# A change to a kernel

A Trainium2 kernel in raw Bass. Each change is traced through the code before it is run; then its result is given, and at the end why.

## The inputs

The reference program's inputs, by name, type and shape:

~~~text
L0_attn_hidden_states: float32 [16, 512, 256]
L0_attn_qkv_w: float32 [768, 256]
L0_attn_q_norm_w: float32 [256]
L0_attn_k_norm_w: float32 [256]
L0_attn_lr_proj_w: float32 [12, 256]
L0_attn_lr_proj_b: float32 [12]
L0_attn_w0: float32 [4, 128, 64]
L0_attn_w1: float32 [4, 64, 128]
L0_attn_w2: float32 [4, 128, 64]
L0_ffn_centroids: float32 [16, 256]
L0_ffn_expert_biases: float32 [16]
L0_ffn_Wr: float32 [16, 256, 256]
L0_ffn_br: float32 [16, 256]
L0_ffn_Ws: float32 [2, 256, 256]
L0_ffn_bs: float32 [2, 256]
L1_attn_gamma: float32 [256]
L1_attn_w_qkv: float32 [256, 3072]
L1_attn_w_out: float32 [1024, 256]
L1_ffn_weight: float32 [256, 256]
L1_ffn_alpha: float32 [1]
L1_ffn_bias: float32 [256]
~~~

## The kernel

This version passes the check below. Parts that the changes do not touch are left out, as marked.

~~~python
from contextlib import ExitStack
import concourse.bass as bass
from concourse import mybir
F32 = mybir.dt.float32
F32R = mybir.dt.float32r
ALU = mybir.AluOpType
ACT = mybir.ActivationFunctionType
AX = mybir.AxisListType
P = 128
D = 256
KD = D // P
NE = 16
NS = 2
FH, FD, FM = 4, 64, 128
H, DH = 16, 64
S = 512
TB = S // P
HP = H // 2
U = 2
GU = TB // U
TOP = 2
class Step:
    def __init__(self, reg, scale, const):
        self.reg, self.scale, self.const = reg, scale, const
    def __add__(self, d):
        return Step(self.reg, self.scale, self.const + d)
    def slot(self, ring):
        assert self.reg is None or self.scale % ring == 0
        return self.const % ring
    def within(self, lo, hi):
        return True if self.reg is not None else lo <= self.const < hi
    def times(self, per, k=0):
        base = per * self.const + k
        return base if self.reg is None else self.reg * (self.scale * per) + base
def after(eng, sem, per, step, k):
    value = step.times(per, k)
    if step.reg is not None:
        assert step.scale * per + per * step.const + k > 0
        eng.wait_ge(sem, value)
    elif value > 0:
# ... lines 41 to 50 stand in the diff
            return ctx.enter_context(nc.sbuf_tensor(name, shape, dt))
        self.place = sb("place", [P, TOP, tiles], mybir.dt.uint32)
        self.place_f = sb("place_f", [P, TOP, tiles])
        self.step = sb("step", [P, NE])
        self.share = [sb(f"share{k}", [P, tiles]) for k in range(TOP)]
        self.ident = sb("ident_f", [P, P])
        self.ident_r = sb("ident_r", [P, P], F32R)
        self.wtern = sb("wtern", [P, KD, D])
        self.alpha_bc = sb("alpha_bc", [P, 1])
        self.table = sb("table", [1, 2 * 2 * P], mybir.dt.uint32)
class Ahead:
    RING = 6
    def __init__(self, nc, ctx, io, part):
        self.acc = ctx.enter_context(nc.sbuf_tensor("acc_s", [P, self.RING, U, D], F32))
        self.x = ctx.enter_context(nc.sbuf_tensor("x_s", [P, self.RING, U, D], F32))
        self.a_in = [ctx.enter_context(nc.semaphore(f"a_in{i}_s")) for i in range(self.RING)]
        self.part = part
        self.x_dram = io["x"].rearrange("(u t p) d -> u p t d", t=U, p=P)
    def load(self, sp, u):
        g, half = u // GU, u % GU * U * P
# ... lines 71 to 84 stand in the diff
            return ctx.enter_context(nc.sbuf_tensor(f"{name}_a", shape, dt))
        def sem(name):
            return ctx.enter_context(nc.semaphore(f"{name}_a"))
        def bank(name, n=1):
            return ctx.enter_context(nc.psum_tensor(f"{name}_a", [P, n, 512], F32))
# ... lines 90 to 103 left out
        before = sb("before", [P, P], F32R)
# ... lines 105 to 126 left out
        qn, acc = ahead.x[:, 0:2], ahead.x[:, 2:4]
# ... lines 128 to 144 left out
        psT = bank("psT")
        psQ = bank("psQ")
# ... lines 147 to 152 stand in the diff
        (const_in, const_pool, const_dve, w1_act, wr_act, wr_dve, tern_dve, tern_pe, ln_dve, ln_pool, ln_act, t_pe,
         t_act, r_pe, r_act, r_dve, z_pool, zs_dve, zq_dve, q_pe, q_act, g_pe, g_act, g_dve, b_pe, b_act,
         rt_dve, rt_act, c_pe, tb_dve, ends_in) = map(sem, (
             "const_in", "const_pool", "const_dve", "w1_act", "wr_act", "wr_dve", "tern_dve", "tern_pe", "ln_dve", "ln_pool",
# ... lines 157 to 164 left out
        def halves(ap):
            return ap.rearrange("(k p) n -> p k n", p=P)
        def weights_of_experts(c):
            return slice(None), c // 8, slice(c % 8 * NE * D // 8, (c % 8 + 1) * NE * D // 8)
# ... lines 169 to 171 left out
        def _(sp):
# ... lines 173 to 195 left out
            for v in steps:
# ... lines 197 to 200 left out
                if v == NU - 1:
                    sp.wait_ge(tb_dve, 1)
                    for h in range(2):
                        at = nc.values_load_multi_w_load_instructions(
                            ends_u[0:1, h * 8:(h + 1) * 8], engines=[mybir.EngineType.SP], min_val=0, max_val=NE * region - P,
                            skip_runtime_bounds_check_because="an end is a region's base and a count of at most N rows", bass_reorder=False)[1]
                        for e in range(8):
                            sp.dma_start(rows[bass.ds(at[e], P), :], zeros[:]).then_inc(ends_in, 16)
                    sp.wait_ge(tb_dve, 13)
                    for k in range(2):
                        sp.dma_start(kept.table[0:1, k * 2 * P:(k + 1) * 2 * P].rearrange("a (p h) -> a p h", p=P),
                                     jobs_u[:, k]).then_inc(ends_in, 16)
                if 0 <= u < NU:
                    need(sp, b_act, 1, u, 1)
# ... lines 215 to 224 stand in the diff
            for r in range(2):
                sp.wait_ge(stored[r], 16 * (NU // 2))
        @block.gpsimd
        def _(g):
            own = [0]
            def const(ins):
                ins.then_inc(const_pool, 1)
# ... lines 232 to 280 left out
        def _(a):
# ... lines 282 to 289 left out
            for v in steps:
# ... lines 291 to 323 left out
                if v % 2 == 1 and 0 <= (v + 5) // 2 < GN:
                    g = (v + 5) // 2
                    need(a, ln_dve, 9, g, 9)
                    if g >= XN:
                        a.wait_ge(sent[g % XN], 16 * TOP * TB * (g // XN))
                        need(a, t_pe, 1, GU * (g - XN) + GU - 1, 1)
                    for t in range(TB):
                        a.activation(xn[:, g % XN, t], x[:, g % XR, t], ACT.Identity, bias=rstd[:, g % 2, 2, t:t + 1],
                                     scale=rstd[:, g % 2, 1, t:t + 1]).then_inc(ln_act, 1)
                q = (v + 2) // 2
                if v % 2 == 0 and 0 <= q < GN:
                    need(a, rt_dve, ROUTE, q, 2)
# ... lines 336 to 345 stand in the diff
            own = [0]
            def chain(ins):
# ... lines 348 to 422 left out
            def make_tables():
# ... lines 424 to 434 left out
                v.tensor_reduce(jobs_f[:, 0], upto[:, 0], AX.X, ALU.add).then_inc(tb_dve, 1)
                v.tensor_tensor(upto[:, 1], upto[:, 0], in_tiles(tiles_f[:, 0], 2), ALU.mult).then_inc(tb_dve, 1)
                last[0] += 2
                v.wait_ge(tb_dve, last[0])
                v.tensor_scalar(jobs_u[:, 0], jobs_f[:, 0], float(NE - 1), float(D), ALU.min, ALU.mult)
                tables(v.tensor_reduce(jobs_f[:, 1], upto[:, 1], AX.X, ALU.add))
                tables(v.scalar_tensor_tensor(out=jobs_f[:, 2], in0=jobs_f[:, 0], scalar=float(region), in1=jcol[:, 2:4],
# ... lines 442 to 457 stand in the diff
                    need(v, z_pool, 2, f1, 2)
                    root = roots[:, f1 % 4]
                    v.scalar_tensor_tensor(out=qs[:, f1 % 4, 0], in0=root[:, :, FH:FH + 1].to_broadcast([P, U, FH]),
                                           scalar=1e-5, in1=root[:, :, 0:FH], op0=ALU.mult, op1=ALU.add).then_inc(zq_dve, 1)
# ... lines 462 to 469 left out
                if 0 <= f3 < NU:
# ... lines 471 to 473 left out
                    at = f3 % GU * U
                    v.tensor_tensor(qw[:, f3 % 3], psR[:, :, 0:D], in_tiles(qw_bc[:], U), ALU.mult).then_inc(r_dve, 1)
                    v.tensor_tensor(score[:, f3 // GU % 2, at:at + U], psR[:, :, D:D + NE], in_tiles(ebias_bc[:], U),
                                    ALU.add).then_inc(r_dve, 1)
                if s % 2 == 1 and 0 <= (s + 1) // 2 < GN:
# ... lines 479 to 486 stand in the diff
                    g = (s + 5) // 2
                    need(v, ln_pool, 2, g, 2)
                    v.scalar_tensor_tensor(out=rstd[:, g % 2, 2], in0=mv[:, g % 2, :, 0], scalar=-1.0, in1=rstd[:, g % 2, 1],
                                           op0=ALU.mult, op1=ALU.mult).then_inc(ln_dve, 1)
                if 0 <= f3 < NU:
                    need(v, r_act, 3, f3, 3)
                    v.tensor_reduce(sums[:, f3 % 4, :, 0:FH], z2[:, f3 % 2].rearrange("p t (h d) -> p t h d", h=FH), AX.X,
                                    ALU.add).then_inc(zs_dve, 1)
# ... lines 495 to 508 left out
                if s == -6:
                    v.wait_ge(const_pool, POOL_CONST)
                    for to, of in ((before[:], masks[:, 0]), (behind[:], masks[:, 1]), (every[:], masks[:, 2]),
                                   (kept.ident_r[:], kept.ident[:]), (rank_up[:], counts_i[:, 0:NE]),
                                   (ebase[:], counts_i[:, NE:2 * NE]), (jcol[:], counts_i[:, 2 * NE:2 * NE + 4])):
                        v.tensor_copy(to, of).then_inc(const_dve, 1)
                    v.wait_ge(const_dve, 7)
                if s == -5:
                    rest_of_weights()
                if s == -3:
# ... lines 519 to 525 stand in the diff
            def hidden(u, p):
                c = 2 * u + p
# ... lines 528 to 538 left out
            for v in steps:
# ... lines 540 to 591 left out
                if 0 <= u < NU:
# ... lines 593 to 603 left out
                    first = (2 * (u - m) + m) % 8
                    for j in range(2):
                        mm = pe.matmul(psB[j * FD:(j + 1) * FD, 0], w1[:, 2 * m + j], th[:, first:first + 3:2, j], start=False, stop=True,
                                       skip_group_check=True)
                    mm.then_inc(b_pe, 1)
# ... lines 609 to 615 stand in the diff
        def sem(name):
            return ctx.enter_context(nc.semaphore(f"{name}_e"))
# ... lines 618 to 624 stand in the diff
        shift = sb("shift", list(kept.place_f.shape))
        moved = sb("moved", list(kept.place_f.shape))
        psT = bank("psT", 2)
        psY = bank("psY", 3)
        x_in = [sem(f"x_in{i}") for i in range(XS)]
        y_out = [sem(f"y_out{i}") for i in range(4)]
        place_pool, t_pe, t_act, t_dve, y_pe, y_dve = map(sem, (
            "place_pool", "t_pe", "t_act", "t_dve", "y_pe", "y_dve"))
        PAIRS = jobs // U
        def flat(ap):
            return ap.rearrange("p a b c -> p (a b c)")
        block = ctx.enter_context(nc.Block())
        GROUP = 8
        class Offsets:
            def __init__(self, engine, first, most):
                self.engine, self.first, self.most, self.held = engine, first, most, {}
            def load(self, g):
                n = min(GROUP, jobs - g * GROUP)
                if n > 0 and g not in self.held:
                    at = self.first + g * GROUP
                    self.held[g] = nc.values_load_multi_w_load_instructions(
                        kept.table[0:1, at:at + n], engines=[self.engine], min_val=0, max_val=self.most,
                        skip_runtime_bounds_check_because="the tables are made from counts and clamped on the chip", bass_reorder=False)[1]
# ... lines 648 to 655 left out
        def _(sp):
            source = Offsets(mybir.EngineType.SP, 2 * P, rows.shape[0] - P)
            def load(j):
                if j < jobs:
                    source.ahead(j)
                    need(sp, t_pe, 1, (j - XS) // U, 1)
                    sp.dma_start(xs[:, j % XS].bitcast(F32), rows[bass.ds(source[j], P), :]).then_inc(x_in[j % XS], 16)
            for j in range(5 * U):
                load(j)
            for n in range(PAIRS):
                for t in range(U):
# ... lines 667 to 672 stand in the diff
                sp.wait_ge(y_out[r], 16 * len(range(r, PAIRS, 4)))
        @block.gpsimd
        def _(g):
            g.tensor_copy(moved[:], kept.place_f[:]).then_inc(place_pool, 1)
            for e in range(1, NE):
                g.tensor_scalar(shift[:], kept.place_f[:], float(e * region), kept.step[:, e - 1:e], ALU.is_ge,
                                ALU.mult).then_inc(place_pool, 1)
                g.wait_ge(place_pool, 2 * e)
                g.tensor_tensor(moved[:], moved[:], shift[:], ALU.add).then_inc(place_pool, 1)
# ... lines 682 to 707 left out
        def _(pe):
# ... lines 709 to 723 left out
            for n in range(PAIRS):
# ... lines 725 to 728 left out
                for t in range(U):
                    j = n * U + t
                    at = weights[j]
                    out = psY[:, n % 3, t * D:(t + 1) * D]
                    for k in range(KD):
                        left = [part[:, n % 2, t, k] for part in xt]
                        right = [part[:, k, bass.ds(at, D)] for part in wr]
                        pe.matmul(out, left[0], right[0], start=(k == 0), stop=False)
# ... lines 737 to 743 stand in the diff
    LEAST = 1e-12 * float(D) ** -0.5
    with ExitStack() as ctx:
        def sb(name, shape, dt=F32):
            return ctx.enter_context(nc.sbuf_tensor(f"{name}_s", shape, dt))
        def sem(name):
            return ctx.enter_context(nc.semaphore(f"{name}_s"))
        def bank(name, n=1):
            return ctx.enter_context(nc.psum_tensor(f"{name}_s", [P, n, 512], F32))
# ... lines 752 to 758 stand in the diff
        root = sb("root", [P, 2, 2, W])
        newton = sb("newton", [P, 3, 2, W])
# ... lines 761 to 763 left out
        base = sb("base", [P, 2, U, D])
        psA = bank("psA", 4)
        psT = bank("psT", 2)
        psF = bank("psF", 2)
# ... lines 768 to 775 stand in the diff
            return ap.rearrange("p a b c -> p (a b c)")
        def factor(u, i, t):
# ... lines 778 to 781 left out
        def _(sp):
            def load(u):
                if u < NU:
                    need(sp, s_dve, SD, u - AR, 4)
                    ahead.load(sp, u)
            def base_rows(u):
                if u >= 0:
# ... lines 789 to 794 stand in the diff
                load(u + AR)
                b, t = u // GU, u % GU * U
                need(sp, t_act, 1, u, 1)
                for i in range(U):
# ... lines 799 to 810 stand in the diff
                    sp.dma_start(early.xT[1][:].bitcast(F32), xT_dram[0]).then_inc(early.xt_in, 16)
            base_rows(NU - 2)
            base_rows(NU - 1)
            for r in range(2):
                sp.wait_ge(stored[r], 32 * (NU // 2))
                sp.wait_ge(based[r], 16 * (NU // 2))
        @block.gpsimd
        def _(g):
            def gather(u):
                need(g, s_dve, SD, u - YR, 4)
                for t in range(U):
                    n = u * U + t
                    for k in range(TOP):
                        g.indirect_dma_start(out=y[:, u % YR, t, k], out_offset=None, in_=results[:, :],
                                             in_offset=bass.IndirectOffsetOnAxis(ap=kept.place[:, k, n:n + 1], axis=0)
# ... lines 826 to 833 stand in the diff
                        need(a, f_dve, FC, w - 1, FC)
                        need(a, t_pe, 1, u - 2, 1)
                        for t in range(U):
                            a.activation(xr[:, u % 2, t], x1[:, u % XR, t], ACT.Identity, bias=factor(u, SHIFT, t),
                                         scale=factor(u, SCALE, t)).then_inc(x_act, 1)
                for u in range(2 * w - 2, 2 * w):
                    if u >= 0:
# ... lines 841 to 844 left out
                        a.activation(flat(xrt[:, u % 2]), psT[:, u % 2], ACT.Copy).then_inc(t_act, 1)
                if w < NW:
                    need(a, v_dve, 1, w, 1)
# ... lines 848 to 858 stand in the diff
                    if u >= 2:
                        v.wait_ge(based[u % 2], 16 * (u // 2))
                    for t in range(U):
                        v.scalar_tensor_tensor(out=base[:, u % 2, t], in0=psF[:, u % 2, t * D:(t + 1) * D], scalar=factor(u, GAIN, t),
                                               in1=x1[:, u % XR, t], op0=ALU.mult, op1=ALU.add).then_inc(o_dve, 1)
# ... lines 864 to 890 left out
            def factors(w):
# ... lines 892 to 908 left out
                v.scalar_tensor_tensor(out=f[:, SHIFT], in0=mv[:, w % 2, :, 0], scalar=-1.0, in1=f[:, SCALE],
                                       op0=ALU.mult, op1=ALU.mult).then_inc(f_dve, 1)
            for w in range(NW + 2):
# ... lines 912 to 914 left out
                finish(2 * w - 4)
                gathered(2 * w + 1)
# ... lines 917 to 922 stand in the diff
                if u < NU:
                    pe.wait_ge(a_in[u % AR], 32 * (u // AR + 1))
                    need(pe, s_dve, SD, u - 4, 2)
                    for t in range(U):
                        pe.matmul(psA[:, u % 4, t * D:(t + 1) * D], kept.ident[:], x[:, u % AR, t], start=True, stop=False,
                                  skip_group_check=True)
                        for m in range(KD):
                            at = (t * KD + m) * P
# ... lines 931 to 933 left out
            def turn(u):
                need(pe, x_act, U, u, U)
                need(pe, t_act, 1, u - 2, 1)
                for t in range(U):
                    for k in range(KD):
                        at = (t * KD + k) * P
# ... lines 940 to 958 left out
def phase_b(nc, io, xT_dram, base_dram, early):
    B = base_dram.shape[0]
# ... lines 961 to 963 left out
    with ExitStack() as ctx:
        def sb(name, shape, dt=F32):
            return ctx.enter_context(nc.sbuf_tensor(f"{name}_b", shape, dt))
        def sem(name):
            return ctx.enter_context(nc.semaphore(f"{name}_b"))
# ... lines 969 to 976 stand in the diff
        qB = sb("qB", [P, 4, S], F32R)
        top, low_half = slice(0, DH), slice(DH, 2 * DH)
        pf = sb("pf", [P, 2, 2, S])
        pp = [sb(f"pp_{p}", [P, 2, 2, S], F32R) for p in ("hi", "lo")]
        vals = [sb("vals_hi", [P, TB, H, DH + 1], F32R), sb("vals_lo", [P, TB, H, DH], F32R)]
        outs = early.outs
        inverse = sb("inverse", [P, 2, S])
        otf = sb("otf", [P, S])
        spread = sb("spread", [P, 2, 2, TB])
        ot = [sb(f"ot_{p}", [P, HP, S], F32R) for p in ("hi", "lo")]
        xT, xt_in = early.xT, early.xt_in
        acc = sb("acc", [P, TB, D])
        ident = sb("ident", [P, P], F32R)
# ... lines 990 to 1009 stand in the diff
        out_st = [sem(f"out_st{t}") for t in range(TB)]
# ... lines 1011 to 1030 stand in the diff
            return ap.rearrange("p (h d) -> p h d", h=HP)
        UNITS = {0: ("V", 0, 3), 1: ("O", -1, 2), 2: ("O", -1, 3), 3: ("V", 0, 4), 4: ("V", 0, 5),
                 5: ("V", 0, 6), 6: ("V", 0, 7), 7: ("O", -1, 4), 8: ("O", -1, 5), 9: ("O", -1, 6),
# ... lines 1034 to 1039 left out
        def unit(g):
            kind, d, number = UNITS[g.const % H]
# ... lines 1042 to 1055 left out
        def for_steps(eng, step):
            for g in range(-3, H):
                step(Step(None, H, g))
            if B > 2:
                with eng.Fori(1, B - 1) as it:
                    for h in range(H):
                        step(Step(it, H, h))
            for g in range(H * (B - 1), NH + 11):
# ... lines 1064 to 1071 stand in the diff
                after(sp, out_st[t], 16, b + -1, 16)
                sp.dma_start(acc[:, t], base_dram[b.times(1), :, t, :]).then_inc(base_in[t], 16)
            def spread_sums(g):
                m = g + -1
                if m.within(0, NH):
                    j, pair = m.const % 2, pair_at(m, 0)
                    row, r = (1 - j) * DH, pair.slot(2)
                    after(sp, nm_act, 4, pair, 2 * j + 1)
# ... lines 1080 to 1089 stand in the diff
                    two = slice(2 * p.slot(2), 2 * p.slot(2) + 2)
                    after(sp, kq_act, 4, p, 2)
                    sp.dma_start(kA[DH:2 * DH, two].bitcast(F32), kA[0:DH, two].bitcast(F32)).then_inc(dup_k, 16)
# ... lines 1093 to 1103 left out
                if g.const % 2 == 1:
                    if done.within(0, NP):
# ... lines 1106 to 1110 left out
                        for j in range(2):
                            sp.dma_start(inverse[j * DH:(j + 1) * DH, r],
                                         inverse_dram[r, j].partition_broadcast(DH)).then_inc(inv_in, 16)
                    spread_sums(g)
                def last_unit(g):
# ... lines 1116 to 1122 stand in the diff
                if b is not None:
                    after(sp, o_dve, 8, b, TB + t + 1)
                    sp.dma_start(out_dram[b.times(1), t], acc[:, t]).then_inc(out_st[t], 16)
# ... lines 1126 to 1132 left out
        def _(pool):
# ... lines 1134 to 1142 left out
            def step(g):
# ... lines 1144 to 1157 left out
                if g.const % 2 == 0 and p.within(0, NP):
# ... lines 1159 to 1161 left out
                    pool.tensor_tensor(otf[:], outs[:, p.slot(2)], inverse[:, p.slot(2)], ALU.mult).then_inc(nm_pool, 1)
                if g.within(0, NH):
                    low(1)
# ... lines 1165 to 1180 stand in the diff
            def step(g):
                def exp(c):
                    after(a, st_pe, 2, g, c + 1)
                    after(a, pl_pool, 2, g + -1, c + 1)
                    a.activation(pf[:, c], psS[:], ACT.Exp).then_inc(exp_act, 1)
                def high():
                    after(a, exp_act, 2, g, 1)
                    after(a, pv_pe, 2, g + -1, 1)
                    a.activation(pp[0][:, 0], pf[:, 0], ACT.Copy).then_inc(ph_act, 1)
                def values_high():
                    if unit(g) is not None and unit(g)[0] == "V":
                        kind, b, number = unit(g)
                        half, t = number // TB, number % TB
                        after(a, v_pe, 8, b, number + 1)
                        after(a, pv_pe, 2, Step(b.reg, H, (b.const - 1) * H + half * 8 + 7), 2)
                        if number == 0 and b.reg is None and b.const == 0:
# ... lines 1197 to 1204 stand in the diff
                if p is not None:
                    after(a, kq_pe, 2, p, 1)
# ... lines 1207 to 1227 left out
                if g.const % 2 == 0 and done.within(0, NP):
# ... lines 1229 to 1231 left out
                    else:
                        after(a, o_pe, 8, batch(g + -4), 1)
                        if done.slot(HP) >= HP - KD and batch(g).within(0, B):
                            after(a, xl_dve, KD, batch(g), KD)
                    a.activation(ot[0][:, done.slot(HP)], otf[:], ACT.Copy).then_inc(ot_act, 1)
                values_high()
# ... lines 1238 to 1270 stand in the diff
            def step(g):
                p = q_unit(g)
                def low(dst, hi, j, k, scale):
                    slot = 2 * p.slot(2) + j
                    after(v, kq_act, 4, p, k)
                    v.scalar_tensor_tensor(out=dst(slot), in0=psX[j * DH:(j + 1) * DH, 0], scalar=scale,
                                           in1=hi[0:DH, slot].bitcast(F32), op0=ALU.mult,
                                           op1=ALU.subtract).then_inc(kq_dve, 1)
# ... lines 1279 to 1316 left out
                if unit(g) is not None:
# ... lines 1318 to 1323 left out
                    else:
# ... lines 1325 to 1329 left out
                        v.tensor_tensor(acc[:, t], psY[:, 0, 0:D], acc[:, t], ALU.add).then_inc(o_dve, 1)
# ... lines 1331 to 1335 left out
                if g.const % 2 == 1 and done.within(0, NP):
                    for j in range(2):
# ... lines 1338 to 1351 stand in the diff
        @block.tensor
        def _(pe):
            def three(out, left, right, start, stop):
                (lh, ll), (rh, rl) = left, right
                pe.matmul(out, lh, rh, start=start, stop=False)
                pe.matmul(out, lh, rl, start=False, stop=False)
# ... lines 1358 to 1373 stand in the diff
                    after(pe, kq_dve, 4, p + -1, 4)
                else:
                    after(pe, kq_dve, 4, p, 2)
                for k in range(KD):
                    cols = slice(first, first + P)
                    mm = three(psX[:, 0], (wqkv[0][:, k, cols], wqkv[1][:, k, cols]),
                               (xT[0][:, k], xT[1][:, k]), k == 0, k == KD - 1)
                mm.then_inc(kq_pe, 1)
# ... lines 1382 to 1422 left out
            def shared(g):
                if unit(g) is not None:
                    kind, b, number = unit(g)
                    half, t = number // TB, number % TB
                    if former(g) is not None:
# ... lines 1428 to 1435 stand in the diff
                        for k in range(KD):
                            mm = three(psY[:, 0], (xT[0][:, k, rows], xT[1][:, k, rows]),
                                       (wqkv[0][:, k, cols], wqkv[1][:, k, cols]), k == 0, k == KD - 1)
# ... lines 1439 to 1445 left out
            def step(g):
                here, n, m = g.within(0, NH), g + 1, g + -1
                first = g.reg is None and g.const == -3
# ... lines 1449 to 1476 left out
def two_layers(nc, **io):
    N = io["x"].shape[0]
    B = N // S
    region = N + P
    jobs = 2 * ((TOP * N + NE * (P - 1)) // P // 2 + 1)
    spare = jobs - TOP * N // P
    rows = nc.dram_tensor("rows_dram", [NE * region + spare * P, D], F32, kind="Internal").ap()
    results = nc.dram_tensor("results_dram", [jobs * P, D], F32, kind="Internal").ap()
    part = nc.dram_tensor("part_dram", [N // P // U, P, U, D], F32, kind="Internal").ap()
    xT = nc.dram_tensor("xT_dram", [B, P, KD, S], F32, kind="Internal").ap()
    base = nc.dram_tensor("base_dram", [B, P, TB, D], F32, kind="Internal").ap()
    with ExitStack() as ctx:
        early = Early(nc, ctx)
# ... lines 1490 to 1503 stand in the diff
    a = {k: np.asarray(v) for k, v in i.items()}
    return {
# ... lines 1506 to 1527 left out
    shape = inputs["L0_attn_hidden_states"].shape
    nc = bacc.Bacc("TRN2", target_bir_lowering=False, num_devices=1, dynamic_dma_scratch_size=8192)
    arrays, io = {}, {}
# ... lines 1531 to 1533 left out
        io[name] = nc.dram_tensor(f"{name}_dram", value.shape, mybir.dt.from_np(value.dtype), kind="ExternalInput").ap()
# ... lines 1535 to 1538 left out
~~~

## The check

Each version is built for the chip and then run in the instruction-level simulator with its race detector on. The run must end, and the outputs must be finite and agree with the reference within bounds. A version can fail by a data race, a semaphore race, a deadlock, NaN or inf, wrong values, a read of memory that it has not written, or a refusal by the build. The simulator fills memory that was never written with NaN and refuses most reads of bytes that still belong to an earlier tile.

## Change 1, to the kernel above

~~~diff
--- before.py
+++ after.py
@@ -41,10 +41,16 @@
         eng.wait_ge(sem, value)
 class Early:
     def __init__(self, nc, ctx):
+        self.halves = [ctx.enter_context(nc.sbuf_tensor(f"w_{p}", [P, KD * NE * D], F32R)) for p in ("hi", "lo")]
+        n, m = KD * 3 * H * DH, HP * D
+        assert n + m == KD * NE * D
+        self.wqkv = [w[:, 0:n].rearrange("p (k n) -> p k n", k=KD) for w in self.halves]
+        self.wout = [w[:, n:n + m].rearrange("p (q n) -> p q n", q=HP) for w in self.halves]
         self.xT = [ctx.enter_context(nc.sbuf_tensor(f"xT_{p}", [P, KD, S], F32R)) for p in ("hi", "lo")]
         self.outs = ctx.enter_context(nc.sbuf_tensor("outs", [P, 2, S], F32))
         self.gamma1 = ctx.enter_context(nc.sbuf_tensor("gamma1", [P, KD], F32))
-        self.xt_in, self.k_in, self.gamma_in = [ctx.enter_context(nc.semaphore(n)) for n in ("xt_in", "k_in", "gamma_in")]
+        self.xt_in, self.gamma_in, self.xh_act, self.xl_dve = [
+            ctx.enter_context(nc.semaphore(n)) for n in ("xt_in", "gamma_in", "xh_act", "xl_dve")]
 class Kept:
     def __init__(self, nc, ctx, tiles, jobs):
         def sb(name, shape, dt=F32):
@@ -71,14 +77,33 @@
         sp.dma_start(self.acc[:, u % self.RING], self.part[g * GU:(g + 1) * GU].rearrange("m p a b -> p m (a b)")[:, :, half:half + U * P]
                      ).then_inc(self.a_in[u % self.RING], 16)
         sp.dma_start(self.x[:, u % self.RING], self.x_dram[u]).then_inc(self.a_in[u % self.RING], 16)
+class Second:
+    def __init__(self, nc, ctx, io, early):
+        self.raw = ctx.enter_context(nc.sbuf_tensor("w_raw", [P, 2 * NE * D], F32))
+        self.w_in = [ctx.enter_context(nc.semaphore(f"w_in{i}")) for i in range(2)]
+        n, m = 3 * H * DH, HP * D
+        self.sources = [(slice(k * n, (k + 1) * n), io["w_qkv"][k * P:(k + 1) * P, :]) for k in range(KD)]
+        self.sources.append((slice(KD * n, KD * n + m), io["w_out"].rearrange("(q p) n -> p q n", p=P)))
+        self.pieces = []
+        for j in range(3 * H * DH // S):
+            for k in range(KD):
+                at = slice(k * n + j * S, k * n + (j + 1) * S)
+                self.pieces.append((self.raw[:, at], [w[:, k, j * S:(j + 1) * S] for w in early.wqkv], k))
+        for j in range(HP * D // S):
+            at = slice(KD * n + j * S, KD * n + (j + 1) * S)
+            self.pieces.append((self.raw[:, at].rearrange("p (q n) -> p q n", n=D), [w[:, 2 * j:2 * j + 2] for w in early.wout], None))
+    def load(self, sp, i):
+        at, source = self.sources[i]
+        to = self.raw[:, at] if i < KD else self.raw[:, at].rearrange("p (q n) -> p q n", n=D)
+        sp.dma_start(to, source).then_inc(self.w_in[min(i, KD) // KD], 16)
 def need(eng, sem, per, n, k):
     if per * n + k > 0 and n >= 0:
         eng.wait_ge(sem, per * n + k)
-def route(nc, io, rows, part, region, jobs, kept, ahead, raw, wr_hi, bias_bc, raw_in):
+def route(nc, io, rows, part, region, jobs, kept, ahead, wr, raw, bias_bc):
     x_dram = io["x"].rearrange("(g t p) d -> g p t d", t=TB, p=P)
     GN = x_dram.shape[0]
     NU = GN * GU
-    XR, XN, XT = 3, 5, 8
+    XR, XN, XT, RW = 3, 5, 8, 2
     spare = rows.shape[0] - NE * region
     with ExitStack() as ctx:
         def sb(name, shape, dt=F32):
@@ -147,6 +172,7 @@
         psB = bank("psB")
         psC = bank("psC")
         small_in = [sem(f"small_in{i}") for i in range(7)]
+        raw_in = [sem(f"raw_in{i}") for i in range(RW)]
         x_in = [sem(f"x_in{i}") for i in range(XR)]
         stored = [sem(f"stored{i}") for i in range(2)]
         sent = [sem(f"sent{i}") for i in range(XN)]
@@ -215,10 +241,12 @@
                     sp.dma_start(part[u], acc[:, u % 2]).then_inc(stored[u % 2], 16)
                 if v % 2 == 0 and v >= -4:
                     load_x((v + 4) // 2 + XR)
-                if v >= 0 and v < 16:
-                    k, q = v // 8, v % 8
+                c = v - 1
+                if 0 <= c < 16:
+                    k, q = c // 8, c % 8
                     cols = slice(q * NE * D // 8, (q + 1) * NE * D // 8)
-                    sp.dma_start(raw[:, k, cols], io["wr_t"][k * P:(k + 1) * P, cols]).then_inc(raw_in, 16)
+                    need(sp, wr_dve, 1, c - RW, 1)
+                    sp.dma_start(raw[:, c % RW], io["wr_t"][k * P:(k + 1) * P, cols]).then_inc(raw_in[c % RW], 16)
             for r in range(XN):
                 sp.wait_ge(sent[r], 16 * TOP * TB * len(range(r, GN, XN)))
             sp.wait_ge(ends_in, 16 * (NE + spare // P + 2 + 1))
@@ -336,10 +364,10 @@
                     a.activation(expo[:, q % 2], expo[:, q % 2], ACT.Exp).then_inc(rt_act, 1)
                 if v == -5:
                     rest_of_weights()
-                if 4 <= v < 20:
-                    at = weights_of_experts(v - 4)
-                    a.wait_ge(raw_in, 16 * (v - 3))
-                    a.activation(wr_hi[at], raw[at], ACT.Copy).then_inc(wr_act, 1)
+                c = v - 2
+                if 0 <= c < 16:
+                    a.wait_ge(raw_in[c % RW], 16 * (c // RW + 1))
+                    a.activation(wr[0][weights_of_experts(c)], raw[:, c % RW], ACT.Copy).then_inc(wr_act, 1)
         @block.vector
         def _(v_):
             v = v_
@@ -442,16 +470,16 @@
                                               op0=ALU.mult, op1=ALU.add))
                 v.scalar_tensor_tensor(out=jobs_u[:, 1], in0=jobs_f[:, 1], scalar=-float(P), in1=jobs_f[:, 2],
                                        op0=ALU.mult, op1=ALU.add).then_inc(tb_dve, 1)
-            def weights_low(first, end):
-                for c in range(first, end):
+            def weights_low(c):
+                if 0 <= c < 16:
                     at = weights_of_experts(c)
                     v.wait_ge(wr_act, c + 1)
-                    v.tensor_tensor(raw[at].bitcast(F32R), raw[at], wr_hi[at].bitcast(F32), ALU.subtract).then_inc(wr_dve, 1)
+                    v.tensor_tensor(wr[1][at], raw[:, c % RW], wr[0][at].bitcast(F32), ALU.subtract).then_inc(wr_dve, 1)
             for s in steps:
                 f1, f3, f4 = s + 1, s + 3, s + 4
+                weights_low(s - 3)
                 if s == NU - 1:
                     make_tables()
-                    weights_low(0, 4)
                 if 0 <= s < NU:
                     hidden_product(s, 0)
                 if 0 <= f1 < NU:
@@ -479,8 +507,6 @@
                     choose((s + 1) // 2)
                 if s % 2 == 0 and 0 <= s // 2 < GN:
                     settle_places(s // 2)
-                if s == NU - 1:
-                    weights_low(4, 8)
                 if 0 <= s < NU:
                     hidden_product(s, 1)
                 if s % 2 == 1 and 0 <= (s + 5) // 2 < GN:
@@ -519,7 +545,6 @@
                     ternary_delta()
                 if s == -1:
                     ternary()
-            weights_low(8, 16)
         @block.tensor
         def _(pe):
             pe.wait_ge(const_pool, POOL_CONST)
@@ -609,7 +634,7 @@
                 if v == -1:
                     pe.wait_ge(tern_dve, 7)
                     pe.matmul(psB[:, 0, 0:1], masks[:, 2], delta[:, 0:1], start=True, stop=True).then_inc(tern_pe, 1)
-def experts(nc, io, rows, results, region, jobs, kept, ahead, raw, wr_hi, bias_bc, raw_in):
+def experts(nc, io, rows, results, region, jobs, kept, ahead, second, wr, bias_bc):
     with ExitStack() as ctx:
         def sb(name, shape, dt=F32):
             return ctx.enter_context(nc.sbuf_tensor(f"{name}_e", shape, dt))
@@ -618,7 +643,6 @@
         def bank(name, n=1):
             return ctx.enter_context(nc.psum_tensor(f"{name}_e", [P, n, 512], F32))
         XS = 12
-        wr = [wr_hi, raw[:].bitcast(F32R)]
         xs = sb("xs", [P, XS, D], F32R)
         xt = [sb(f"xt_{p}", [P, 2, U, KD, P], F32R) for p in ("hi", "lo")]
         ys = sb("ys", [P, 4, U, D])
@@ -667,6 +691,8 @@
                     load((n + 5) * U + t)
                 need(sp, y_dve, U, n, U)
                 sp.dma_start(out_dram[n], ys[:, n % 4]).then_inc(y_out[n % 4], 16)
+                if n in (16, 28, 40):
+                    second.load(sp, (n - 16) // 12)
                 if n >= PAIRS - 5 and n < PAIRS - 2:
                     ahead.load(sp, n - PAIRS + 5)
             for r in range(4):
@@ -737,7 +763,7 @@
                         pe.matmul(out, left[0], right[1], start=False, stop=False)
                         mm = pe.matmul(out, left[1], right[0], start=False, stop=(k == KD - 1))
                 mm.then_inc(y_pe, 1)
-def settle(nc, io, results, part, xT_dram, base_dram, early, kept, ahead):
+def settle(nc, io, results, part, xT_dram, base_dram, early, kept, ahead, second, room):
     NU = part.shape[0]
     NW, W = NU // 2, 2 * U
     AR, YR, XR = ahead.RING, 6, 6
@@ -752,7 +778,7 @@
         eps = sb("eps", [P, 2, W])
         acc, x, a_in = ahead.acc, ahead.x, ahead.a_in
         y = sb("y", [P, YR, U, TOP, D])
-        x1 = sb("x1", [P, XR, U, D])
+        x1 = room[:, 0:XR * U * D].rearrange("p (r t d) -> p r t d", r=XR, t=U)
         stats = sb("stats", [P, 2, U, 6])
         mv = sb("mv", [P, 2, W, 2])
         vs = sb("vs", [P, 2, 2, W])
@@ -768,8 +794,8 @@
         y_in = [sem(f"y_in{i}") for i in range(YR)]
         stored = [sem(f"stored{i}") for i in range(2)]
         based = [sem(f"based{i}") for i in range(2)]
-        (const_pool, s_dve, v_dve, f_dve, s_act, p_pe, x_act, t_pe, t_act, f_pe, o_dve) = map(sem, (
-            "const_pool", "s_dve", "v_dve", "f_dve", "s_act", "p_pe", "x_act", "t_pe", "t_act", "f_pe", "o_dve"))
+        (w_act, w_dve, gamma_dve, const_pool, s_dve, v_dve, f_dve, s_act, p_pe, x_act, t_pe, t_act, f_pe, o_dve) = map(sem, (
+            "w_act", "w_dve", "gamma_dve", "const_pool", "s_dve", "v_dve", "f_dve", "s_act", "p_pe", "x_act", "t_pe", "t_act", "f_pe", "o_dve"))
         SD, FC = 4 + 2 + 2, 9
         SCALE, SHIFT, GAIN = 3, 4, 5
         def flat(ap):
@@ -789,6 +815,9 @@
                     b, t = u // GU, u % GU * U
                     need(sp, o_dve, U, u, U)
                     sp.dma_start(base_dram[b, :, t:t + U, :], base[:, u % 2]).then_inc(based[u % 2], 16)
+            for k in range(KD):
+                sp.dma_start(early.gamma1[:, k:k + 1],
+                             io["gamma"][k * P:(k + 1) * P].rearrange("(p a) -> p a", a=1)).then_inc(early.gamma_in, 16)
             for u in range(3, AR):
                 load(u)
             for u in range(NU):
@@ -799,12 +828,6 @@
                     at = slice((t + i) * P, (t + i + 1) * P)
                     sp.dma_start(xT_dram[b, :, :, at], xrt[:, u % 2, i]).then_inc(stored[u % 2], 16)
                 base_rows(u - 2)
-                if u == 3:
-                    for k in range(KD):
-                        sp.dma_start(early.gamma1[:, k:k + 1],
-                                     io["gamma"][k * P:(k + 1) * P].rearrange("(p a) -> p a", a=1)).then_inc(early.gamma_in, 16)
-                    cols = slice(H * DH, H * DH + S)
-                    sp.dma_start(early.outs[:], io["w_qkv"].rearrange("(k p) n -> p k n", p=P)[:, :, cols]).then_inc(early.k_in, 16)
                 if u == GU + 1:
                     for r in range(2):
                         sp.wait_ge(stored[r], 32)
@@ -826,8 +849,21 @@
                                              ).then_inc(y_in[u % YR], 16)
             for u in range(NU):
                 gather(u)
+        def pieces_of(w):
+            return range(min(max(2 * (w - 2), 0), PIECES), min(max(2 * (w - 1), 0), PIECES))
+        PIECES = len(second.pieces)
+        ROWS_AT = 12
         @block.scalar
         def _(a):
+            def split_high(i):
+                source, (hi, lo), k = second.pieces[i]
+                if k is None:
+                    a.wait_ge(second.w_in[1], 16)
+                    a.activation(hi, source, ACT.Copy).then_inc(w_act, 1)
+                else:
+                    a.wait_ge(second.w_in[0], 16 * KD)
+                    a.wait_ge(gamma_dve, 1)
+                    a.activation(hi, source, ACT.Copy, scale=early.gamma1[:, k:k + 1]).then_inc(w_act, 1)
             for w in range(NW + 1):
                 for u in range(2 * w - 2, 2 * w):
                     if u >= 0:
@@ -848,11 +884,27 @@
                     need(a, f_dve, FC, w - 2, 3)
                     a.activation(root[:, w % 2].rearrange("p a b -> p (a b)"), vs[:, w % 2].rearrange("p a b -> p (a b)"),
                                  ACT.Sqrt).then_inc(s_act, 1)
+                for i in pieces_of(w):
+                    split_high(i)
+                if w == ROWS_AT:
+                    a.wait_ge(early.xt_in, 16)
+                    a.activation(early.xT[0][:], early.xT[1][:].bitcast(F32), ACT.Copy).then_inc(early.xh_act, 1)
         @block.vector
         def _(v):
             v.memset(eps[:, 0], 1e-5).then_inc(const_pool, 1)
             v.memset(eps[:, 1], 1e-34).then_inc(const_pool, 1)
             v.wait_ge(const_pool, 2)
+            v.wait_ge(early.gamma_in, 16 * KD)
+            v.tensor_scalar(early.gamma1[:], early.gamma1[:], 1.0, None, ALU.add).then_inc(gamma_dve, 1)
+            v.wait_ge(gamma_dve, 1)
+            def split_low(i):
+                source, (hi, lo), k = second.pieces[i]
+                v.wait_ge(w_act, i + 1)
+                if k is None:
+                    v.tensor_tensor(lo, source, hi.bitcast(F32), ALU.subtract).then_inc(w_dve, 1)
+                else:
+                    v.scalar_tensor_tensor(out=lo, in0=source, scalar=early.gamma1[:, k:k + 1], in1=hi.bitcast(F32), op0=ALU.mult,
+                                           op1=ALU.subtract).then_inc(w_dve, 1)
             def finish(u):
                 if 0 <= u < NU:
                     need(v, f_pe, 1, u, 1)
@@ -917,6 +969,13 @@
                 if w < NW:
                     variances(w)
                 finish(2 * w - 3)
+                for i in pieces_of(w - 1):
+                    split_low(i)
+                if w - 1 == ROWS_AT:
+                    v.wait_ge(early.xh_act, 1)
+                    for k in range(KD):
+                        v.tensor_tensor(early.xT[1][:, k], early.xT[1][:, k].bitcast(F32), early.xT[0][:, k].bitcast(F32),
+                                        ALU.subtract).then_inc(early.xl_dve, 1)
         @block.tensor
         def _(pe):
             def parts(u):
@@ -969,8 +1028,7 @@
         inverse_dram = nc.dram_tensor("inverse_dram", [2, 2, S], F32, kind="Internal").ap()
         def bank(name, n=1):
             return ctx.enter_context(nc.psum_tensor(f"{name}_b", [P, n, 512], F32))
-        wqkv = [sb(f"wqkv_{p}", [P, KD, 3 * H * DH], F32R) for p in ("hi", "lo")]
-        wout = [sb(f"wout_{p}", [P, HP, D], F32R) for p in ("hi", "lo")]
+        wqkv, wout = early.wqkv, early.wout
         kA = sb("kA", [P, 4, S], F32R)
         qA = sb("qA", [P, 4, S], F32R)
         kB = sb("kB", [P, 4, S], F32R)
@@ -990,20 +1048,19 @@
         own_tile = sb("own_tile", [TB, TB])
         raw_x = ot[0][:, HP - KD:HP]
         fbias_bc = sb("fbias_bc", [P, D])
-        gamma1, gamma_in = early.gamma1, early.gamma_in
         negmax = sb("negmax", [P, 2, TB], F32R)
         psN = bank("psN", 2)
         psS = bank("psS", 2)
         psV = bank("psV", 2)
         psX = bank("psX")
         psY = bank("psY")
-        w_in = [early.k_in] + [sem(f"w_in{i}") for i in range(1, 8)]
-        (w_act, w_dve, ready, const_dve, kq_pe, kq_act, kq_dve, dup_k, sn_pe, mx_dve, mt_pe, mr_dve,
+        (ready, const_dve, kq_pe, kq_act, kq_dve, dup_k, sn_pe, mx_dve, mt_pe, mr_dve,
          st_pe, exp_act, ph_act, ph_dve, pl_pool, pv_pe, nm_act, nm_dve, nm_pool, inv_out, inv_in, ot_act, ot_pool, v_pe, v_act, v_dve, o_pe, o_dve) = map(sem, (
-             "w_act", "w_dve", "ready", "const_dve", "kq_pe", "kq_act", "kq_dve", "dup_k", "sn_pe",
+             "ready", "const_dve", "kq_pe", "kq_act", "kq_dve", "dup_k", "sn_pe",
              "mx_dve", "mt_pe", "mr_dve", "st_pe", "exp_act", "ph_act", "ph_dve", "pl_pool", "pv_pe", "nm_act", "nm_dve", "nm_pool", "inv_out", "inv_in", "ot_act",
              "ot_pool", "v_pe", "v_act", "v_dve", "o_pe", "o_dve"))
-        gamma_dve, fb_in, fb_dve, xh_act, xl_dve = map(sem, ("gamma_dve", "fb_in", "fb_dve", "xh_act", "xl_dve"))
+        fb_in, fb_dve = map(sem, ("fb_in", "fb_dve"))
+        xh_act, xl_dve = early.xh_act, early.xl_dve
         dup_q = [sem(f"dup_q{j}") for j in range(2)]
         spread_in = [sem(f"spread_in{j}") for j in range(2)]
         base_in = [sem(f"base_in{t}") for t in range(TB)]
@@ -1011,20 +1068,6 @@
         READY = 6
         def flat(ap):
             return ap.rearrange("p a b -> p (a b)")
-        chunks = []
-        wqkv_v = io["w_qkv"].rearrange("(k p) n -> p k n", p=P)
-        for which, half in ((1, 0), (0, 0), (2, 0), (2, 1), (1, 1), (0, 1)):
-            first = which * H * DH + half * S
-            cols = slice(first, first + S)
-            chunks.append((wqkv_v[:, :, cols], [w[:, :, cols] for w in wqkv], True))
-        wout_v = io["w_out"].rearrange("(q p) n -> p q n", p=P)
-        for q in range(2):
-            part = slice(4 * q, 4 * (q + 1))
-            chunks.append((wout_v[:, part], [w[:, part] for w in wout], False))
-        SPLITS = {-4: range(0, 3), -3: [3, 4], -2: [5, 6], -1: [7]}
-        STAGES = [flat(outs[:]), flat(pf[:, 0]), flat(pf[:, 1]), flat(inverse[:]), flat(acc[:])]
-        def staged(c):
-            return STAGES[c % len(STAGES)].rearrange("p (a b) -> p a b", a=chunks[c][0].shape[1])
         def value_slots(part, t, half):
             return vals[part][:, t, half * HP:(half + 1) * HP, 0:DH]
         def value_heads(ap):
@@ -1064,8 +1107,6 @@
                 step(Step(None, H, g))
         @block.sync
         def _(sp):
-            def load_weights(c):
-                sp.dma_start(staged(c), chunks[c][0]).then_inc(w_in[c], 16)
             def load_x(b):
                 sp.dma_start(raw_x.bitcast(F32), xT_dram[b.times(1)]).then_inc(xt_in, 16)
             def load_base(b, t):
@@ -1080,10 +1121,6 @@
                     sp.dma_start(spread[:, r, j], inverse[row:row + 1, r].rearrange("a (p t) -> a p t", p=P)[0:1])\
                         .then_inc(spread_in[j], 16)
             sp.dma_start(fbias_bc[:], io["fbias"].partition_broadcast(P)).then_inc(fb_in, 16)
-            for c in range(1, len(chunks)):
-                if c >= len(STAGES):
-                    sp.wait_ge(w_dve, KD * (c - len(STAGES) + 1))
-                load_weights(c)
             def step(g):
                 p = q_unit(g)
                 if p is not None:
@@ -1116,7 +1153,6 @@
                     kind, b, number = unit(g) or ("", None, 0)
                     return (b, number - TB) if kind == "O" and number >= TB else (None, None)
                 if g.reg is None and g.const == 0:
-                    sp.wait_ge(w_dve, KD * len(STAGES))
                     for t in range(TB):
                         load_base(Step(None, 1, 0), t)
                 b, t = last_unit(g)
@@ -1165,16 +1201,6 @@
             for_steps(pool, step)
         @block.scalar
         def _(a):
-            def split_high(c):
-                src, (hi, lo), scaled = chunks[c]
-                if c == 0:
-                    a.wait_ge(gamma_dve, 1)
-                a.wait_ge(w_in[c], 16)
-                if scaled:
-                    for k in range(KD):
-                        a.activation(hi[:, k], staged(c)[:, k], ACT.Copy, scale=gamma1[:, k:k + 1]).then_inc(w_act, 1)
-                else:
-                    a.activation(hi, staged(c), ACT.Copy).then_inc(w_act, KD)
             def rows_high(b, source):
                 after(a, xt_in, 16, b, 16)
                 a.activation(xT[0][:], source.bitcast(F32), ACT.Copy).then_inc(xh_act, 1)
@@ -1197,8 +1223,6 @@
                             a.wait_ge(ready, READY)
                         a.activation(value_slots(0, t, half), value_heads(psY[:, 0]), ACT.Copy).then_inc(v_act, 1)
                 here, p = g.within(0, NH), q_unit(g)
-                if g.reg is None and g.const == 0:
-                    a.wait_ge(w_dve, KD * len(chunks))
                 def part(dst, j, scale):
                     a.activation(dst[0:DH, 2 * p.slot(2) + j], psX[j * DH:(j + 1) * DH, 0], ACT.Copy,
                                  scale=scale).then_inc(kq_act, 1)
@@ -1238,33 +1262,12 @@
                 if g.const % H == 12 and g.within(0, NH) and batch(g, 1).within(0, B):
                     after(a, kq_pe, 2, pair_at(g, 2), 2)
                     rows_high(batch(g, 1), raw_x)
-                if g.reg is None:
-                    for c in SPLITS.get(g.const, ()):
-                        split_high(c)
-            split_high(0)
-            rows_high(Step(None, 1, 0), xT[1][:])
-            for c in SPLITS[-4][1:]:
-                split_high(c)
             for_steps(a, step)
         @block.vector
         def _(v):
-            v.wait_ge(gamma_in, 16 * KD)
-            v.tensor_scalar(gamma1[:], gamma1[:], 1.0, None, ALU.add).then_inc(gamma_dve, 1)
             v.memset(kB[top].bitcast(F32), 0.0).then_inc(const_dve, 1)
             v.wait_ge(const_dve, 1)
             v.memset(kB[0:TB].bitcast(F32), 1.0).then_inc(const_dve, 1)
-            v.wait_ge(gamma_dve, 1)
-            def split_low(c):
-                src, (hi, lo), scaled = chunks[c]
-                if scaled:
-                    for k in range(KD):
-                        v.wait_ge(w_act, KD * c + k + 1)
-                        v.scalar_tensor_tensor(out=lo[:, k], in0=staged(c)[:, k], scalar=gamma1[:, k:k + 1],
-                                               in1=hi[:, k].bitcast(F32), op0=ALU.mult,
-                                               op1=ALU.subtract).then_inc(w_dve, 1)
-                else:
-                    v.wait_ge(w_act, KD * (c + 1))
-                    v.tensor_tensor(lo, staged(c), hi.bitcast(F32), ALU.subtract).then_inc(w_dve, KD)
             def rows_low(b, source, k):
                 after(v, xh_act, 1, b, 1)
                 v.tensor_tensor(xT[1][:, k], source[:, k].bitcast(F32), xT[0][:, k].bitcast(F32), ALU.subtract).then_inc(xl_dve, 1)
@@ -1338,14 +1341,6 @@
                         after(v, spread_in[j], 16, done, 16)
                     r = done.slot(2)
                     v.reciprocal(spread[:, r], spread[:, r]).then_inc(nm_dve, 1)
-                if g.reg is None:
-                    for c in SPLITS.get(g.const, ()):
-                        split_low(c)
-            split_low(0)
-            for k in range(KD):
-                rows_low(Step(None, 1, 0), xT[1][:], k)
-            for c in SPLITS[-4][1:]:
-                split_low(c)
             v.wait_ge(ready, READY)
             v.tensor_copy(ident[:], otf[:, 0:P]).then_inc(const_dve, 1)
             for_steps(v, step)
@@ -1358,16 +1353,12 @@
                 return pe.matmul(out, ll, rh, start=False, stop=stop)
             pe.wait_ge(ready, READY)
             pe.wait_ge(const_dve, 2)
-            def split(c):
-                pe.wait_ge(w_dve, KD * (c + 1))
             def values(part, h, t):
                 return vals[part][:, t, h]
             def kq(g, p, which):
                 if p is None:
                     return
                 first = (1 if which == 0 else 0) * H * DH + p.slot(HP) * P
-                if p.reg is None and p.const in (0, HP // 2):
-                    split(which if p.const == 0 else 4 + which)
                 b = Step(p.reg, 1, p.const // HP)
                 if which == 0:
                     after(pe, xl_dve, KD, b, KD)
@@ -1428,8 +1419,6 @@
                         k, fb, n = former(g)
                         after(pe, v_dve if k == "V" else o_dve, 8, fb, n + 1)
                     rows = slice(t * P, (t + 1) * P)
-                    if b.reg is None and b.const == 0 and t == 0:
-                        split({"V": 2, "O": 6}[kind] + half)
                     if kind == "V":
                         after(pe, xl_dve, KD, b, KD)
                         cols = slice(2 * H * DH + half * S, 2 * H * DH + (half + 1) * S)
@@ -1490,14 +1479,12 @@
         with ExitStack() as first:
             kept = Kept(nc, first, N // P, jobs)
             ahead = Ahead(nc, first, io, part)
-            with ExitStack() as hold:
-                raw = hold.enter_context(nc.sbuf_tensor("wr_raw", [P, KD, NE * D], F32))
-                wr_hi = hold.enter_context(nc.sbuf_tensor("wr_hi", [P, KD, NE * D], F32R))
-                bias_bc = hold.enter_context(nc.sbuf_tensor("bias_bc", [P, NE * D], F32))
-                raw_in = hold.enter_context(nc.semaphore("wr_raw_in"))
-                route(nc, io, rows, part, region, jobs, kept, ahead, raw, wr_hi, bias_bc, raw_in)
-                experts(nc, io, rows, results, region, jobs, kept, ahead, raw, wr_hi, bias_bc, raw_in)
-            settle(nc, io, results, part, xT, base, early, kept, ahead)
+            wr = [w[:].rearrange("p (k n) -> p k n", k=KD) for w in early.halves]
+            bias_bc = first.enter_context(nc.sbuf_tensor("bias_bc", [P, NE * D], F32))
+            route(nc, io, rows, part, region, jobs, kept, ahead, wr, early.outs, bias_bc)
+            second = Second(nc, first, io, early)
+            experts(nc, io, rows, results, region, jobs, kept, ahead, second, wr, bias_bc)
+            settle(nc, io, results, part, xT, base, early, kept, ahead, second, bias_bc)
         phase_b(nc, io, xT, base, early)
 def lay_out(i):
     import numpy as np
~~~

### Trace

1. The diff in order.
 - `Early`: `halves` (two `[P, 8192]` F32R), `wqkv` and `wout` views; semaphores `xh_act`, `xl_dve` added and `k_in` dropped.
 - `Second`: `w_raw` `[P, 8192]`, `w_in[0..1]`, three loads, a list of pieces.
 - `route`: `raw` becomes a two-slot ring (passed `early.outs`), `raw_in[2]`, loads at `v=c+1`, ACT at `c+2`, DVE at `c+3`.
 - `experts`: `wr` passed in; `second.load` at n = 16, 28, 40.
 - `settle`: `x1` lies in `room` (`bias_bc`); gamma load moves to the start; `k_in` load removed; splits and first rows added on ACT and DVE.
 - `phase_b`: staging, splits, gamma and their waits removed.
 - `two_layers`: new lifetimes.

2. Shapes. `n = 2*3*16*64 = 6144`, `m = 8*256 = 2048`; the sum is 8192 = `KD*NE*D`, so the assert holds. `wr` as `(k n)` gives n = 4096; `weights_of_experts(c)` picks k = c//8 and 512 columns. `raw[:, c % RW]` is one `[P, 512]` slot of `outs [P, 2, 512]`. These match.

3. Route ring. Can a load overwrite a slot still being read? c=0 and c=1: `need` with n = -2 and -1 waits for nothing, and both slots are fresh. c=2 waits `wr_dve >= 1`, meaning the DVE subtraction of piece 0 is done; that DVE op waited `wr_act >= 1`, so the ACT read is done too. c=15 waits `wr_dve >= 14`, piece 13, same slot 1. ACT's wait for c is `16*(c//2+1)`: c=0 and c=1 need 16, c=14 and c=15 need 128, on separate semaphores per slot. At most one load per semaphore is in flight, so the Trainium skill's warning about two DMAs sharing one semaphore is met. Closed.

4. Could the ring deadlock? SP at the end of step v waits DVE's `weights_low(v-3)`, which stands first in DVE step v. It needs ACT's step v-1, which needs the SP load of step v-2. Every dependence goes back to the same or an earlier step, and DVE reaches step v on data from earlier SP steps as far as the printed lines show. The chain needs steps up to s = 18; the old code also ran ACT up to v = 19, so the step range reaches it.

5. `w_raw` is allocated after `route` closes, over route's freed bytes. Does a route DMA still touch those bytes? SP drains `sent`, `stored` and `ends_in` at route's end, ACT, DVE and PE consumed the other loads, and the block ends. Experts then fills it: `sources[0]`, `[1]` increment `w_in[0]` (min(i,2)//2 = 0, 0), `[2]` increments `w_in[1]`. ACT waits 32 and 16, the full totals. Slots in `raw`: k*3072 + j*512 for source k, and 6144 + j*512 for w_out. The pieces number 6*2 + 4 = 16, in the same layout. Closed.

6. Space. Persistent: halves 64 KiB, xT 8, outs 4. With `kept` about 7, `ahead` 24, bias 16, `w_raw` 32 the base is about 155 KiB. Experts adds xs 12, xt 8, ys 8 and little more: about 184. Settle adds y 24, base 4 and transposition buffers, and no x1: about 190. The Trainium skill gives 224 KiB active less descriptor scratch, so neither printed sum is close. Phase B swaps equal sizes.

7. `room`: `XR*U*D = 6*2*256 = 3072` of 4096 columns. Bias readers belong to experts, whose block has closed. `x1` indexing is unchanged.

8. Gamma. SP loads both columns first (32); DVE waits 32, adds 1 in place, increments `gamma_dve`, and waits on it itself. ACT waits `gamma_dve >= 1` before the first scaled piece. No cycle, as SP issues these before any wait.

9. Splits. `pieces_of(2)` is range(0,2), `pieces_of(5)` is range(6,8), `pieces_of(9)` is range(14,16), 10 is empty. ACT at iteration w makes high parts, one `w_act` each; DVE at iteration w+1 waits `w_act >= i+1`. Does ACT's iteration w wait on DVE beyond the start of iteration w+1? The printed waits are `f_dve` for w-1 and w-2 and `v_dve` for w, and `variances(w)` stands before the splits in DVE's iteration w. No cycle on those lines. Every lo write starts from `source * gamma - hi`, as the removed code did. The halves' old reader, experts' PE, is behind the block end.

10. First rows. At u = 3, SP loads `xT_dram[0]` into `xT[1]`; ACT at w = 12 waits `xt_in >= 16`, makes `xT[0]`, `xh_act` = 1. DVE at w = 13 waits and makes two low parts, `xl_dve` = 2. This needs NW >= 12. `n in (16, 28, 40)` suits N = 8192 (jobs 144, PAIRS 72, NW 16). A smaller N such as 4096 would leave PE waiting for ever, but also would make PAIRS 40.

11. Phase B counters. PE for b=0 needs `xl_dve >= 2`: present. Batch 1: `xt_in >= 32`, `xh_act >= 2`, `xl_dve >= 4`, consistent with the carried values, since both semaphores are now the `Early` ones.

12. Removed waits. `w_dve` guarded staging in outs, pf, inverse and acc; no staging remains, so `load_base` at g=0 and exp's `pf` writes have no earlier user. Did they also order the ident copy? PE's `const_dve >= 2` covers both memsets; DVE is strict FIFO by the Trainium skill, and the copy is still before `for_steps`, so any transposition fed by a later DVE result follows it. ACT's first value copy keeps `ready`. PE reads wqkv written in settle, behind the block end. Some users of the removed names may stand in left-out lines; the printed ones are all gone.

13. Weighing. No fault follows from the printed lines. The riskiest access is the w_raw split reading across blocks, closed by `a.wait_ge(second.w_in[0], 16 * KD)` and `a.wait_ge(second.w_in[1], 16)`; the remaining doubt is the row count against `ROWS_AT = 12`. The forecast is a pass.

Verdict before the run: it passes the check (chance of passing: 82 in 100).

### Result

The version passed the check. It also gave the right result on a Trainium2 chip.

## Why change 1 passed

A near version deadlocked:

~~~text
DeadlockException: Deadlock detected!
simulate(): machine quiescent with 48 timeline(s) still parked — deadlock:
  core 0 I-1090: parked on SemWait { wait: SyncWait { sync_type: semaphore, id: 137, ant_name: Some("ln_dve_a"), wait_mode: sem_ge_imm, wait_value: Some(36), wait_reg: None }, receive_overhead_ns: 8 }
  core 0 I-2088: parked on SemWait { wait: SyncWait { sync_type: semaphore, id: 133, ant_name: Some("wr_act_a"), wait_mode: sem_ge_imm, wait_value: Some(1), wait_reg: None }, receive_overhead_ns: 7 }
[cut]
~~~

From that version to this one:

~~~diff
--- before.py
+++ after.py
@@ -242,5 +242,5 @@
                 if v % 2 == 0 and v >= -4:
                     load_x((v + 4) // 2 + XR)
-                c = v
+                c = v - 1
                 if 0 <= c < 16:
                     k, q = c // 8, c % 8
@@ -365,5 +365,5 @@
                 if v == -5:
                     rest_of_weights()
-                c = v - 1
+                c = v - 2
                 if 0 <= c < 16:
                     a.wait_ge(raw_in[c % RW], 16 * (c // RW + 1))
@@ -478,4 +478,5 @@
             for s in steps:
                 f1, f3, f4 = s + 1, s + 3, s + 4
+                weights_low(s - 3)
                 if s == NU - 1:
                     make_tables()
@@ -507,5 +508,4 @@
                 if s % 2 == 0 and 0 <= s // 2 < GN:
                     settle_places(s // 2)
-                weights_low(s - 1)
                 if 0 <= s < NU:
                     hidden_product(s, 1)
~~~

The riskiest place is the three-engine order of the expert-weight split in `route`, and the near version's run shows how it breaks.

ACT at odd `v` runs `need(a, ln_dve, 9, g, 9)` with `g = (v + 5) // 2`. At `v = 1`, `g = 3`, so it waits for 36. Its weight piece comes last in the step. The near version took `c = v - 1`, so piece 0, the first `wr_act` increment, stood behind that wait.

DVE ran `weights_low(s - 1)` in the middle of step `s`. At `s = 1` that is piece 0, waiting `wr_act >= 1`, and it stood before the `ln_dve` increment for `g = (s + 5) // 2 = 3`. Each engine waits on an increment the other issues later. The message prints exactly `ln_dve_a` 36 and `wr_act_a` 1; that I-1090 is ACT and I-2088 DVE is likely, since no engine is named.

In this version `weights_low(s - 3)` opens DVE's step and ACT takes `c = v - 2`. For its weight piece, DVE step `s` then needs only ACT's step `s - 1`, whose `ln_dve` wait DVE met in step `s - 1` at the latest. The rule, in-order queues blocking behind a wait, shows in the code and the message. The chip run was reported separately.

The trace in hindsight. Step 4 decided it: it placed DVE's wait at ACT's step v-1 and found dependences going back to the same or an earlier step. It did not quote the `ln_dve` wait on which the near version locked, so its argument is incomplete, and step 13 put the main risk in the `w_raw` split instead.

Step 9 is false in "Every lo write starts from `source * gamma - hi`": the 4 `w_out` pieces of 16 use `ALU.subtract` on source and `hi` without gamma.

Steps 5 and 12 rested partly on left-out lines. Step 10's row count was a guess; N = 8192 does give 144 jobs, 72 pairs and NW 16, and the pass settles that `w = 12` is reached.

To carry over. When work is slotted into the step loops of several in-order engines, check for each wait that the engine it depends on does not issue that increment behind a wait on something this engine issues later in the same step.
